# A change to a kernel

A Trainium2 kernel in raw Bass. Each change is traced through the code before it is run; then its result is given, and at the end why.

## The inputs

From the reference program:

~~~python
kernel_name = 'mk_lm_tower_d1_tok_ids256_r4_cce5fc'
~~~

The reference program's inputs, by name, type and shape:

~~~text
x: int32 [128, 128]
L0_tok_emb_table: float32 [129, 64]
L0_tok_W_in: float32 [64, 64]
L0_tok_b_oah: float32 [64]
L0_attn_w_qkv: float32 [768, 64]
L0_attn_w_out: float32 [64, 256]
L0_attn_b_out: float32 [64]
L0_ffn_gamma: float32 [64]
L0_ffn_beta: float32 [64]
L0_ffn_Wr: float32 [64, 8]
L0_ffn_br: float32 [8]
L0_ffn_W1: float32 [8, 64, 128]
L0_ffn_b1: float32 [8, 128]
L0_ffn_W2: float32 [8, 128, 64]
L0_ffn_b2: float32 [8, 64]
~~~

## The kernel

This version passes the check below. Parts that the changes do not touch are left out, as marked.

~~~python
from contextlib import ExitStack
import concourse.bass as bass
from concourse import mybir
F32 = mybir.dt.float32
F32R = mybir.dt.float32r
BF16 = mybir.dt.bfloat16
I32 = mybir.dt.int32
ALU = mybir.AluOpType
ACT = mybir.ActivationFunctionType
AX = mybir.AxisListType
B, T, C = 128, 128, 64
HEADS, DH = 4, 64
E, H = 8, 128
GB = 4
NG = B // GB
GT = GB * T
VROWS = T + 1
ROW = 3 * C // 2 + C
SCALE = DH ** -0.5
EPS_LN = 1e-5
EPS_NRM = 1e-12
BIG = 3.0e38
def live(unit, count=NG):
    return not isinstance(unit, int) or 0 <= unit < count
def ge(eng, sem, value):
    if not isinstance(value, int) or value > 0:
        eng.wait_ge(sem, value)
def build_program(nc, x, emb_ext, w_in_t, b_oah, w_qkv, w_out_t, b_out, gamma, beta, w_r, b_r,
                  w1, b1_t, w2, b2, out):
    with ExitStack() as ctx:
        def sb(name, shape, dt=F32):
            return ctx.enter_context(nc.sbuf_tensor(name, shape, dt))
        def ps(name):
            return ctx.enter_context(nc.psum_tensor(name, [128, 512], F32))
        def sem(name):
            return ctx.enter_context(nc.semaphore(name))
        def ring(name, shape, dt=F32, n=2):
            return [sb(f"{name}{i}", shape, dt) for i in range(n)]
# ... lines 39 to 55 left out
        w_in_sb = sb("w_in_sb", [C, C])
        b_oah_bc = sb("b_oah_bc", [128, C])
        b_out_bc = sb("b_out_bc", [128, C])
        qkv = sb("qkv", [DH, 3 * HEADS, 2, C])
        wo = sb("wo", [DH, HEADS, C])
# ... lines 61 to 74 left out
        descend = sb("descend", [128, GB, E])
        resid = sb("resid", [T, B, C])
        ids = ring("ids", [128, GT], I32)
        pe_rows = ring("pe_rows", [T, GB, ROW])
# ... lines 79 to 84 left out
        rcnt = ring("rcnt", [T, GB])
        h0 = ring("h0", [T, GB, C])
        hcur = ring("hcur", [T, GB, C])
        hsum = ring("hsum", [T, GB])
        nmean = ring("nmean", [T, GB])
# ... lines 90 to 95 left out
        xdiag = ring("xdiag", [128, GB, 2, T])
        xs = ring("xs", [128, GT], F32R)
        z = [ring(f"z{p}", [128, GT]) for p in range(2)]
        u = ring("u", [T, GB, HEADS, C + 1])
        nmax = ring("nmax", [T, HEADS])
        prob = ring("prob", [T, HEADS, T])
        probT = ring("probT", [T, HEADS, T])
        rden = ring("rden", [T, HEADS])
        onorm = ring("onorm", [T, 2, HEADS, C])
        attn = ring("attn", [T, 2, C])
        xT = ring("xT", [128, GT])
        xs2 = ring("xs2", [128, GT], F32R)
        lg = ring("lg", [T, GB, E])
        top = ring("top", [T, GB])
        top2 = ring("top2", [T, GB])
        eq = ring("eq", [T, GB, E])
        rank = ring("rank", [T, GB, E])
        best = ring("best", [T, GB])
        hot1 = ring("hot1", [T, GB, E])
# ... lines 115 to 117 left out
        th = ring("th", [T, GB])
        half = sb("half", [T, GB])
        whalf = ring("whalf", [T, GB])
        wfirst = ring("wfirst", [T, GB])
# ... lines 122 to 130 left out
        table = nc.dram_tensor("table", (256, ROW), F32, kind="Internal").ap()
        S = [ps("psS0"), ps("psS1")]
        PT = [ps("psT0"), ps("psT1")]
        O = [ps("psO0"), ps("psO1")]
        M = [ps("psM0"), ps("psM1")]
        s_ld_x, s_ld_emb, s_ld_att, s_ld_ffn = (sem(n) for n in ("ld_x", "ld_emb", "ld_att", "ld_ffn"))
        s_const, s_zero, s_one = sem("const"), sem("zero"), sem("one")
        s_causal = sem("causal_done")
        s_xflt, s_xT, s_keyT, s_len, s_start, s_startf = (sem(n) for n in ("xflt", "xTd", "keyT", "len", "start", "startf"))
        s_emb, s_table, s_e0, s_n0, s_nrm0 = (sem(n) for n in ("emb", "tabled", "e0", "n0", "nrm0d"))
        s_fold, s_split, s_w1 = sem("fold"), sem("split"), sem("w1split")
        s_b2z = sem("b2z")
        s_ids = [sem("ids_a"), sem("ids_b")]
        s_rows = [sem("rows_a"), sem("rows_b")]
        (s_rel, pe_n2, s_n2, s_n2g, s_rn, pe_p1, s_p1s, pe_o1, s_cnt, s_rcnt, s_h0, s_h, s_hsum, s_nmean,
         s_xc, s_sq, s_vsum, s_var, s_rstd, s_xn, s_base_h) = (
            sem(f"a_{n}") for n in ("rel", "pe_n2", "n2", "n2g", "rn", "pe_p1", "p1s", "pe_o1", "cnt", "rcnt", "h0",
                                    "h", "hsum", "nmean", "xc", "sq", "vsum", "var", "rstd", "xn", "base_h"))
        (pe_d, s_xdiag, s_xhi, s_xs, pe_z, s_z, pe_u01, pe_u23, s_u01, s_u23) = (
            sem(f"a_{n}") for n in ("pe_d", "xdiag", "xhi", "xs", "pe_z", "z", "pe_u01", "pe_u23", "u01", "u23"))
        (pe_dots, s_nmax, s_exp, pe_t, s_pt, pe_v, s_rden, s_on, s_attn, s_h1) = (
            sem(f"a_{n}") for n in ("pe_dots", "nmax", "exp", "pe_t", "pt", "pe_v", "rden", "on", "attn", "h1"))
        (b_hsum, b_nmean, b_xc, b_sq, b_vsum, b_var, b_rstd, b_xn, bpe_d, b_xT, b_xhi, b_xs) = (
            sem(f"b_{n}") for n in ("hsum", "nmean", "xc", "sq", "vsum", "var", "rstd", "xn", "pe_d", "xT", "xhi", "xs"))
        (bpe_lg, b_lg, b_top, b_eq, b_rank, b_best, b_hot1, b_rest, b_top2, b_eq2, b_rank2, b_best2, b_hot2,
         b_gap, b_th, b_wfirst, b_hdif, b_hmul, b_w, bpe_wT, b_wT, bpe_yb, b_base) = (
            sem(f"b_{n}") for n in ("pe_lg", "lg", "top", "eq", "rank", "best", "hot1", "rest", "top2", "eq2", "rank2",
                                    "best2", "hot2", "gap", "th", "wfirst", "hdif", "hmul", "w", "pe_wT", "wT",
                                    "pe_yb", "base"))
        (bpe_l1, b_gelu, bpe_y, b_prod, b_moe, b_final) = (
            sem(f"b_{n}") for n in ("pe_l1", "gelu", "pe_y", "prod", "moe", "out"))
        b_whalf = sem("b_whalf")
        s_store = [sem("store_a"), sem("store_b")]
        block = ctx.enter_context(nc.Block())
        ids_flat = x.rearrange("b t -> (b t)")
        LOOP_A = (4, 30)
        STEPS_A = NG + 2
        LOOP_B = (4, 32)
        STEPS_B = NG + 3
        def sweep(eng, step, loop, steps):
            for k in range(loop[0]):
                step(k, k % 2)
            with eng.Fori(loop[0] // 2, loop[1] // 2) as i:
                step(2 * i, 0)
                step(2 * i + 1, 1)
            for k in range(loop[1], steps):
                step(k, k % 2)
        @block.sync
        def _(sp):
# ... lines 180 to 185 left out
            sp.dma_start(w_in_sb[:], w_in_t).then_inc(s_ld_att, 16)
            sp.dma_start(b_oah_bc[:], b_oah.partition_broadcast(128)).then_inc(s_ld_att, 16)
            sp.dma_start(b_out_bc[:], b_out.partition_broadcast(128)).then_inc(s_ld_att, 16)
            sp.wait_ge(s_emb, 1)
            sp.dma_start(table.rearrange("(c p) n -> p c n", p=128), emb_tab[:]).then_inc(s_table, 16)
            sp.wait_ge(s_table, 16)
            sp.wait_ge(s_start, 1)
            def step(k, par):
                ge(sp, s_rel, k - 1)
                sp.dma_start(ids[par][:], ids_flat[bass.ds(k * GT, GT)].partition_broadcast(128)) \
                  .then_inc(s_ids[par], 16)
                ge(sp, pe_p1, k - 1)
                for b in range(GB):
                    first = sp.value_load(start_i[0:1, bass.ds(k * GB + b, 1)], min_val=0, max_val=T)
                    sp.dma_start(pe_rows[par][:, b, :], table[bass.ds(first, T), :]).then_inc(s_rows[par], 16)
            sweep(sp, step, (2, NG), NG)
            def store(k, par):
                ge(sp, b_final, k + 1)
                sp.dma_start(out[bass.ds(k * GB, GB)].rearrange("b t c -> t b c"), yout[par][:]) \
                  .then_inc(s_store[par], 16)
            sweep(sp, store, (2, NG), NG)
# ... lines 207 to 209 left out
        def _(pool):
# ... lines 211 to 225 left out
            for d in range(2):
                pool.dma_start(gamma2[d * C:d * C + C], gamma.unsqueeze(1)).then_inc(s_ld_ffn, 16)
                pool.dma_start(beta2[d * C:d * C + C], beta.unsqueeze(1)).then_inc(s_ld_ffn, 16)
            pool.wait_ge(s_b2z, 1)
            for b in range(GB):
                pool.dma_start(b2_diag[b * E:b * E + E, b * C:b * C + C], b2).then_inc(s_ld_ffn, 16)
            pool.wait_ge(s_split, 1)
            pool.wait_ge(s_ld_att, 96)
            def add_pair(m_attn, col, par):
                ge(pool, s_attn, m_attn + 1)
                dst = resid[:, bass.ds(col, 2), :]
                pool.tensor_tensor(dst, dst, attn[par][:], ALU.add).then_inc(s_h1, 1)
            def step(k, par):
                a = k - 2
                if live(k):
                    ge(pool, s_p1s, k - 1)
                    pool.wait_ge(s_n2g, k + 1)
                    pool.tensor_tensor(rn[par][:], n2g[par][:], minus_half[0:C, :], ALU.pow).then_inc(s_rn, 1)
                if live(a - 1):
                    add_pair(2 * (a - 1) + 1, (a - 1) * GB + 2, 1)
                if live(k):
                    pool.wait_ge(s_nmean, k + 1)
                    ge(pool, s_xn, k - 1)
                    pool.tensor_tensor(xc[par][:], hcur[par][:], nmean[par][:].unsqueeze(2).broadcast_to([T, GB, C]),
                                       ALU.add).then_inc(s_xc, 1)
                    ge(pool, s_vsum, k - 1)
                    pool.wait_ge(s_xc, k + 1)
                    pool.tensor_tensor(sq[par][:], xc[par][:], xc[par][:], ALU.mult).then_inc(s_sq, 1)
                    pool.tensor_tensor(resid[:, bass.ds(k * GB, GB), :], hcur[par][:],
                                       b_out_bc[:].unsqueeze(1).broadcast_to([T, GB, C]), ALU.add).then_inc(s_base_h, 1)
                    pool.wait_ge(s_var, k + 1)
                    pool.tensor_tensor(rstd[par][:], var[par][:], minus_half[:], ALU.pow).then_inc(s_rstd, 1)
                if live(a):
                    ge(pool, s_base_h, a + 1)
                    add_pair(2 * a, a * GB, 0)
            sweep(pool, step, LOOP_A, STEPS_A + 1)
            def expert_step(k, par):
                opp = 1 - par
                if live(k - 2):
                    g = k - 2
                    pool.wait_ge(b_th, g + 1)
                    pool.tensor_tensor(whalf[par][:], th[par][:], half[:], ALU.mult).then_inc(b_whalf, 1)
                    pool.wait_ge(b_whalf, g + 1)
                    ge(pool, b_hmul, g - 1)
                    pool.tensor_tensor(wfirst[par][:], whalf[par][:], half[:], ALU.add).then_inc(b_wfirst, 1)
                    pool.wait_ge(b_hot2, g + 1)
                    pool.tensor_tensor(hdif[par][:], hot1[par][:], hot2[par][:], ALU.subtract).then_inc(b_hdif, 1)
                    pool.wait_ge(b_hdif, g + 1)
                    pool.wait_ge(b_wfirst, g + 1)
                    pool.tensor_tensor(hmul[par][:], hdif[par][:],
                                       wfirst[par][:].unsqueeze(2).broadcast_to([T, GB, E]), ALU.mult).then_inc(b_hmul, 1)
                    ge(pool, b_prod, 4 * (g - 1))
                    ge(pool, bpe_wT, g - 1)
                    pool.wait_ge(b_hmul, g + 1)
                    pool.tensor_tensor(wfull[par][:], hmul[par][:], hot2[par][:], ALU.add).then_inc(b_w, 1)
                if live(k):
                    pool.wait_ge(b_nmean, k + 1)
                    ge(pool, b_xn, k - 1)
                    pool.tensor_tensor(xc[par][:], resid[:, bass.ds(k * GB, GB), :],
                                       nmean[par][:].unsqueeze(2).broadcast_to([T, GB, C]), ALU.add).then_inc(b_xc, 1)
                    ge(pool, b_vsum, k - 1)
                    pool.wait_ge(b_xc, k + 1)
# ... lines 288 to 291 left out
                if live(k - 3):
# ... lines 293 to 295 left out
                    ge(pool, s_store[opp], 8 * (g - opp))
                    pool.tensor_tensor(yout[opp][:], moe[opp][:], base[opp][:], ALU.add).then_inc(b_final, 1)
            pool.wait_ge(s_xn, NG)
            sweep(pool, expert_step, LOOP_B, STEPS_B)
        @block.tensor
        def _(pe):
            pe.wait_ge(s_const, 1)
            pe.wait_ge(s_xflt, 1)
            pe.transpose(M[0][:, 0:B], x_flt[:], ident[:]).then_inc(s_xT, 1)
            pe.wait_ge(s_keyT, 2)
            pe.matmul(M[1][0:1, 0:B], ones_col[:], maskT[:], start=True, stop=True).then_inc(s_len, 1)
            pe.wait_ge(s_startf, 1)
            pe.wait_ge(s_e0, 1)
            pe.matmul(O[0][0:C, 0:B], emb0_sq[:], start_f[:], start=True, stop=True).then_inc(s_n0, 1)
            pe.wait_ge(s_ld_att, 96)
            for h in range(HEADS):
                pe.matmul(S[0][:, h * C:h * C + C], qkv[:, h, :, :], qkv[:, HEADS + h, 0, :], start=True, stop=True)
            for h in range(HEADS):
                last = pe.matmul(S[1][:, h * C:h * C + C], qkv[:, 2 * HEADS + h, :, :], wo[:, h, :],
                                 start=True, stop=True)
            last.then_inc(s_fold, 1)
            pe.wait_ge(s_split, 1)
            pe.wait_ge(s_nrm0, 1)
            def dots(s, b, par, a):
                q = b % 2
                if b == 0:
                    ge(pe, s_z, a + 1)
                ge(pe, s_exp, s - 1)
                for p in range(2):
                    last = pe.matmul(S[q][:, 2 * p * T:2 * p * T + 2 * T], z[p][par][:, b * T:b * T + T],
                                     xdiag[par][:, b, :, :], start=True, stop=True)
                last.then_inc(pe_dots, 1)
            def turn(s, q):
                ge(pe, s_exp, s + 1)
                ge(pe, s_pt, s - 1)
                for h in range(HEADS):
                    last = pe.transpose(PT[q][:, h * T:h * T + T], prob[q][:, h, :], ident[:])
                last.then_inc(pe_t, 1)
            def weigh(s, b, par, g):
                q = b % 2
                if b == 0:
                    ge(pe, s_u01, g + 1)
                    ge(pe, s_u23, g + 1)
                ge(pe, s_pt, s + 1)
                ge(pe, s_on, s - 1)
                for h in range(HEADS):
                    last = pe.matmul(O[q][:, h * (C + 1):(h + 1) * (C + 1)], probT[q][:, h, :], u[par][:, b, h, :],
                                     start=True, stop=True)
                last.then_inc(pe_v, 1)
            def step(k, par):
                a, opp = k - 2, 1 - par
                if live(a):
                    dots(4 * a, 0, par, a)
                if live(k):
                    rows = pe_rows[par][:].bitcast(BF16)
                    pe.wait_ge(s_rows[par], 32 * (k - par) + 64)
                    ge(pe, s_u01, k - 1)
                    for b in range(GB):
                        last = pe.matmul(M[1][0:C, b:b + 1], pe_rows[par][:, b, 3 * C // 2:ROW],
                                         maskT[:, bass.ds(k * GB + b, 1)], start=True, stop=True)
                    last.then_inc(pe_n2, 1)
                    pe.wait_ge(s_rel, k + 1)
                    ge(pe, s_u23, k - 1)
                    for b in range(GB):
                        for part in range(3):
                            last = pe.matmul(M[0][0:C, b * T:b * T + T], rows[:, b, part * C:part * C + C],
                                             rel[par][:, b, :], start=(part == 0), stop=(part == 2))
                    last.then_inc(pe_p1, 1)
                if live(a - 1):
                    turn(4 * a - 1, 1)
                    weigh(4 * a - 2, 2, opp, a - 1)
                if live(a):
                    dots(4 * a + 1, 1, par, a)
# ... lines 369 to 374 left out
                if live(a):
                    turn(4 * a, 0)
                if live(k):
                    pe.wait_ge(s_p1s, k + 1)
                    for b in range(GB):
                        pe.matmul(M[0][:, GB * C + b:GB * C + b + 1], rel[par][:, b, :], ones_bf[:], start=True, stop=True)
                    for b in range(GB):
                        last = pe.matmul(M[0][:, b * C:b * C + C], p1s[par][:, b * T:b * T + T], w_in_sb[:],
                                         start=True, stop=True)
                    last.then_inc(pe_o1, 1)
                if live(a - 1):
                    weigh(4 * a - 1, 3, opp, a - 1)
                if live(a):
                    dots(4 * a + 2, 2, par, a)
                if live(k - 1):
                    pe.wait_ge(s_xs, k)
                    pe.wait_ge(s_xdiag, k)
                    ge(pe, s_h0, k + 1 if live(k) else 0)
                    for p in range(2):
                        bank = M[1 - p]
                        pe.matmul(bank[:], m_hi[:, p * 2 * C:(p + 1) * 2 * C], xs[opp][:], start=True, stop=False)
                        last = pe.matmul(bank[:], m_lo[:, p * 2 * C:(p + 1) * 2 * C], xs[opp][:], start=False, stop=True)
                    last.then_inc(pe_z, 1)
                if live(a):
                    turn(4 * a + 1, 1)
                    weigh(4 * a, 0, par, a)
                if live(a):
                    dots(4 * a + 3, 3, par, a)
                if live(k - 1):
                    pe.wait_ge(s_z, k)
                    for half, done in ((0, pe_u01), (1, pe_u23)):
                        bank = M[1 - half]
                        for b in range(2):
                            tok = (2 * half + b) * T
                            dst = bank[:, b * HEADS * C:(b + 1) * HEADS * C]
                            pe.matmul(dst, xs[opp][:, tok:tok + T], n_hi[:], start=True, stop=False)
                            last = pe.matmul(dst, xs[opp][:, tok:tok + T], n_lo[:], start=False, stop=True)
                        last.then_inc(done, 1)
                if live(a):
                    turn(4 * a + 2, 0)
                    weigh(4 * a + 1, 1, par, a)
            sweep(pe, step, LOOP_A, STEPS_A + 1)
            pe.wait_ge(s_exp, B)
            pe.wait_ge(s_pt, B)
            pe.wait_ge(s_on, B)
            pe.wait_ge(s_u01, NG)
            pe.wait_ge(s_u23, NG)
            pe.wait_ge(s_ld_ffn, 16 * (10 + GB))
            pe.wait_ge(s_w1, 2)
# ... lines 424 to 467 left out
        def _(act):
            def exps(s, q):
                ge(act, s_nmax, s + 1)
                ge(act, pe_t, s - 1)
                for h in range(HEADS):
                    last = act.activation(prob[q][:, h, :], S[q][:, h * T:h * T + T], ACT.Exp, bias=nmax[q][:, h:h + 1])
                last.then_inc(s_exp, 1)
            def take_turned(s, q):
                ge(act, pe_t, s + 1)
                ge(act, pe_v, s - 1)
                act.copy(probT[q][:], PT[q][:].rearrange("p (h i) -> p h i", h=HEADS)).then_inc(s_pt, 1)
            act.wait_ge(s_split, 1)
            def step(k, par):
                a, opp = k - 2, 1 - par
                if live(a):
                    exps(4 * a, 0)
                if live(a - 1):
                    take_turned(4 * a - 1, 1)
                if live(a):
                    exps(4 * a + 1, 1)
                if live(k - 1):
                    act.wait_ge(pe_d, k)
                    ge(act, pe_dots, 4 * (k - 2))
                    ge(act, s_xs, k - 2)
                    src = M[1][:].rearrange("p (b t) -> p b t", b=GB)
                    act.copy(xdiag[opp][0:C, :, 0, :], src[0:C])
                    act.copy(xdiag[opp][C:128, :, 1, :], src[C:128]).then_inc(s_xdiag, 1)
                if live(a):
                    take_turned(4 * a, 0)
                if live(a):
                    exps(4 * a + 2, 0)
                if live(k - 1):
                    act.wait_ge(pe_z, k)
                    ge(act, pe_dots, 4 * (k - 2))
                    act.copy(z[0][opp][:], M[1][:])
                    act.copy(z[1][opp][:], M[0][:]).then_inc(s_z, 1)
                if live(a):
                    take_turned(4 * a + 1, 1)
                if live(a):
                    exps(4 * a + 3, 1)
                if live(k - 1):
                    act.wait_ge(pe_u01, k)
                    ge(act, pe_v, 4 * (k - 2))
                    act.copy(u[opp][:, 0:2, :, 0:C], M[1][:].rearrange("p (b h c) -> p b h c", b=2, h=HEADS)) \
                       .then_inc(s_u01, 1)
                if live(a):
                    take_turned(4 * a + 2, 0)
            sweep(act, step, LOOP_A, STEPS_A + 1)
            act.wait_ge(s_ld_ffn, 16 * (10 + GB))
            def expert_step(k, par):
                opp = 1 - par
                for e in range(E):
                    if live(k - 2):
                        g, n = k - 2, 8 * (k - 2) + e
                        act.wait_ge(bpe_l1, n + 1)
# ... lines 523 to 535 left out
                    if e == 3 and live(k - 2):
                        act.wait_ge(bpe_wT, k - 1)
                        ge(act, bpe_yb, k - 3)
                        act.copy(wT[par][:], Wb[0:GB * E, 256:256 + T]).then_inc(b_wT, 1)
            L, Dp, Wb = S, PT[0], M[0]
            sweep(act, expert_step, LOOP_B, STEPS_B)
        @block.vector
        def _(dve):
            dve.memset(ones_col[:], 1.0)
            dve.memset(ones_bf[:], 1.0)
            dve.memset(minus_half[:], -0.5)
            dve.memset(half[:], 0.5)
            dve.memset(emb_tab[:], 0.0)
            for r in range(2):
# ... lines 550 to 558 left out
            dve.wait_ge(s_xT, 1)
            dve.tensor_scalar(maskT[:], M[0][:, 0:B], 0.0, None, ALU.not_equal).then_inc(s_keyT, 1)
            dve.tensor_scalar(key[:], M[0][:, 0:B], 0.0, -0.5, ALU.is_equal, ALU.mult).then_inc(s_keyT, 1)
            dve.wait_ge(s_keyT, 2)
            dve.tensor_tensor(key[:], key[:], M[0][:, 0:B], ALU.add).then_inc(s_keyT, 1)
            dve.wait_ge(s_len, 1)
            dve.tensor_scalar(start_f[:], M[1][0:1, 0:B], -1.0, float(T), ALU.mult, ALU.add).then_inc(s_startf, 1)
            dve.wait_ge(s_startf, 1)
            dve.tensor_copy(start_i[:], start_f[:]).then_inc(s_start, 1)
            chain = s_emb_chain = sem("emb_chain")
            dve.wait_ge(s_ld_emb, 32)
            dve.tensor_tensor(emb0_sq[:], emb0[:], emb0[:], ALU.mult).then_inc(s_e0, 1)
# ... lines 571 to 583 left out
            dve.wait_ge(s_fold, 1)
            dve.tensor_scalar(m_hi[:], S[0][:, 0:HEADS * C], SCALE, None, ALU.mult)
            dve.tensor_copy(n_hi[:], S[1][:, 0:HEADS * C]).then_inc(chain, 1)
            dve.wait_ge(chain, 5)
            dve.scalar_tensor_tensor(m_lo[0:C], S[0][0:C, 0:HEADS * C], SCALE, m_hi[0:C].bitcast(F32), ALU.mult, ALU.subtract)
            dve.tensor_tensor(n_lo[0:C], S[1][0:C, 0:HEADS * C], n_hi[0:C].bitcast(F32), ALU.subtract).then_inc(s_split, 1)
            def relation(k, par):
                dve.wait_ge(s_ids[par], 8 * (k - par) + 16)
                ge(dve, pe_o1, k - 1)
                for b in range(GB):
                    last = dve.scalar_tensor_tensor(rel[par][:, b, :], ids[par][:, b * T:b * T + T],
                                                    key[:, bass.ds(k * GB + b, 1)], causal[:], ALU.is_equal, ALU.mult)
                last.then_inc(s_rel, 1)
            def maxima(s, q):
                ge(dve, pe_dots, s + 1)
                ge(dve, s_exp, s - 1)
                dve.tensor_reduce(nmax[q][:], S[q][:].rearrange("p (h j) -> p h j", h=HEADS), AX.X, ALU.max,
                                  negate=True).then_inc(s_nmax, 1)
            def combine(s, b):
                q, m, half = b % 2, b // 2, b % 2
                pair = None
                ge(dve, pe_v, s + 1)
                src = O[q][:, 0:HEADS * (C + 1)].rearrange("p (h c) -> p h c", h=HEADS)
                ge(dve, s_on, s - 1)
                dve.reciprocal(rden[q][:], src[:, :, C]).then_inc(s_rden, 1)
                ge(dve, s_rden, s + 1)
                dve.tensor_tensor(onorm[m][:, half], src[:, :, 0:C], rden[q][:].unsqueeze(2).broadcast_to([T, HEADS, C]),
                                  ALU.mult).then_inc(s_on, 1)
            def add_heads(pair, m, s):
                ge(dve, s_on, s + 1)
                ge(dve, s_h1, pair - 1)
                dve.tensor_reduce(attn[m][:], onorm[m][:].rearrange("p b h c -> p b c h"), AX.X, ALU.add).then_inc(s_attn, 1)
            dve.wait_ge(s_causal, 1)
            dve.wait_ge(s_keyT, 3)
            relation(0, 0)
            def step(k, par):
                a, opp = k - 2, 1 - par
                if live(a):
                    maxima(4 * a, 0)
                if live(k):
                    dve.wait_ge(pe_n2, k + 1)
                    dve.tensor_tensor(n2[par][:], M[1][0:C, 0:GB], nrm0[:, bass.ds(k * GB, GB)], ALU.add).then_inc(s_n2, 1)
                    ge(dve, s_rn, k - 1)
                    dve.wait_ge(s_n2, k + 1)
                    dve.tensor_scalar(n2g[par][:], n2[par][:], EPS_NRM ** 2, None, ALU.max).then_inc(s_n2g, 1)
                if live(a - 1):
                    combine(4 * a - 2, 2)
                if live(k):
                    dve.wait_ge(pe_p1, k + 1)
                    dve.wait_ge(s_rn, k + 1)
                    ge(dve, pe_o1, k - 1)
                    dve.tensor_tensor(p1s[par][:].rearrange("p (b t) -> p b t", b=GB),
                                      M[0][0:C, :].rearrange("p (b t) -> p b t", b=GB),
                                      rn[par][:].unsqueeze(2).broadcast_to([C, GB, T]), ALU.mult).then_inc(s_p1s, 1)
                if live(a):
                    maxima(4 * a + 1, 1)
                if live(a - 1):
                    combine(4 * a - 1, 3)
                    add_heads(2 * (a - 1) + 1, 1, 4 * a - 1)
                if live(k - 1):
                    dve.wait_ge(s_xdiag, k)
                    ge(dve, pe_u23, k - 2)
                    xs_v = xs[opp][:].rearrange("p (b t) -> p b t", b=GB)
                    dve.tensor_copy(xs_v[C:128], xdiag[opp][C:128, :, 1, :]).then_inc(s_xhi, 1)
                    dve.tensor_copy(xs_v[0:C], xdiag[opp][0:C, :, 0, :])
                    dve.wait_ge(s_xhi, k)
                    dve.tensor_tensor(xs_v[C:128], xdiag[opp][C:128, :, 1, :], xs_v[C:128].bitcast(F32),
                                      ALU.subtract).then_inc(s_xs, 1)
                if live(k):
                    dve.wait_ge(pe_o1, k + 1)
                    ge(dve, s_rcnt, k - 1)
                    dve.tensor_scalar(cnt[par][:], M[0][:, GB * C:GB * C + GB], 1.0, None, ALU.max).then_inc(s_cnt, 1)
                    dve.wait_ge(s_cnt, k + 1)
                    ge(dve, s_h0, k - 1)
                    dve.reciprocal(rcnt[par][:], cnt[par][:]).then_inc(s_rcnt, 1)
                    dve.wait_ge(s_rcnt, k + 1)
                    ge(dve, s_h, k - 1)
                    dve.tensor_tensor(h0[par][:], M[0][:, 0:GB * C].rearrange("p (b c) -> p b c", b=GB),
                                      rcnt[par][:].unsqueeze(2).broadcast_to([T, GB, C]), ALU.mult).then_inc(s_h0, 1)
                    dve.wait_ge(s_h0, k + 1)
                    ge(dve, s_base_h, k - 1)
                    dve.tensor_tensor(hcur[par][:], h0[par][:], b_oah_bc[:].unsqueeze(1).broadcast_to([T, GB, C]),
                                      ALU.add).then_inc(s_h, 1)
                if live(a):
                    maxima(4 * a + 2, 0)
                if live(k):
                    dve.wait_ge(s_h, k + 1)
                    ge(dve, s_nmean, k - 1)
                    dve.tensor_reduce(hsum[par][:], hcur[par][:], AX.X, ALU.add).then_inc(s_hsum, 1)
                    dve.wait_ge(s_hsum, k + 1)
                    ge(dve, s_xc, k - 1)
                    dve.tensor_scalar(nmean[par][:], hsum[par][:], -1.0 / C, None, ALU.mult).then_inc(s_nmean, 1)
                if live(a):
                    combine(4 * a, 0)
                if live(a):
                    maxima(4 * a + 3, 1)
                if live(k + 1):
                    relation(k + 1, opp)
                if live(k):
                    dve.wait_ge(s_sq, k + 1)
                    ge(dve, s_var, k - 1)
                    dve.tensor_reduce(vsum[par][:], sq[par][:], AX.X, ALU.add).then_inc(s_vsum, 1)
                    ge(dve, s_rstd, k - 1)
                    dve.wait_ge(s_vsum, k + 1)
                    dve.tensor_scalar(var[par][:], vsum[par][:], 1.0 / C, EPS_LN, ALU.mult, ALU.add).then_inc(s_var, 1)
                if live(a):
                    combine(4 * a + 1, 1)
                    add_heads(2 * a, 0, 4 * a + 1)
                if live(k - 1):
                    dve.wait_ge(pe_u23, k)
                    ge(dve, pe_v, 4 * (k - 2))
                    dve.tensor_copy(u[opp][:, 2:4, :, 0:C], M[0][:].rearrange("p (b h c) -> p b h c", b=2, h=HEADS)) \
                       .then_inc(s_u23, 1)
                if live(k):
                    dve.wait_ge(s_rstd, k + 1)
                    ge(dve, pe_d, k - 1)
                    dve.tensor_tensor(xn[par][:], xc[par][:].unsqueeze(2).broadcast_to([T, GB, 2, C]),
                                      rstd[par][:].unsqueeze(2).unsqueeze(3).broadcast_to([T, GB, 2, C]),
                                      ALU.mult).then_inc(s_xn, 1)
            sweep(dve, step, LOOP_A, STEPS_A + 1)
            dve.wait_ge(s_ld_ffn, 16 * (10 + GB))
            dve.tensor_copy(w1_hi[:], w1_f[:]).then_inc(s_w1, 1)
# ... lines 706 to 710 left out
            def bcast(t, n):
                return t[:].unsqueeze(2).broadcast_to([T, GB, n])
            def route(g, r):
                dve.wait_ge(bpe_lg, g + 1)
                ge(dve, b_rest, g - 1)
                dve.tensor_tensor(lg[r][:], Lg[:, 0:GB * E].rearrange("p (b e) -> p b e", b=GB),
                                  br_bc[:].unsqueeze(1).broadcast_to([T, GB, E]), ALU.add).then_inc(b_lg, 1)
                dve.wait_ge(b_lg, g + 1)
                ge(dve, b_gap, g - 1)
                dve.tensor_reduce(top[r][:], lg[r][:], AX.X, ALU.max).then_inc(b_top, 1)
                dve.wait_ge(b_top, g + 1)
                ge(dve, b_rank2, g - 1)
# ... lines 723 to 726 left out
                dve.wait_ge(b_rank, g + 1)
                dve.tensor_reduce(best[r][:], rank[r][:], AX.X, ALU.max).then_inc(b_best, 1)
                dve.wait_ge(b_best, g + 1)
                ge(dve, b_hdif, g - 1)
                dve.tensor_tensor(hot1[r][:], rank[r][:], bcast(best[r], E), ALU.is_equal).then_inc(b_hot1, 1)
                dve.wait_ge(b_hot1, g + 1)
                ge(dve, b_eq2, g - 1)
                dve.scalar_tensor_tensor(rest[r][:], hot1[r][:], -BIG, lg[r][:], ALU.mult, ALU.add).then_inc(b_rest, 1)
                dve.wait_ge(b_rest, g + 1)
                dve.tensor_reduce(top2[r][:], rest[r][:], AX.X, ALU.max).then_inc(b_top2, 1)
                dve.wait_ge(b_top2, g + 1)
                dve.tensor_tensor(eq[r][:], rest[r][:], bcast(top2[r], E), ALU.is_equal).then_inc(b_eq2, 1)
# ... lines 739 to 742 left out
                dve.wait_ge(b_rank2, g + 1)
                dve.tensor_reduce(best[r][:], rank[r][:], AX.X, ALU.max).then_inc(b_best2, 1)
                dve.wait_ge(b_best2, g + 1)
                ge(dve, b_w, g - 1)
                dve.tensor_tensor(hot2[r][:], rank[r][:], bcast(best[r], E), ALU.is_equal).then_inc(b_hot2, 1)
            def mix(g, b, r):
                s, q = 4 * g + b, b % 2
                dve.wait_ge(bpe_y, s + 1)
                dve.wait_ge(b_w, g + 1)
                ge(dve, b_moe, s - 1)
                dve.tensor_tensor(prod[q][:], Y[q][:].rearrange("p (e c) -> p e c", e=E),
                                  wfull[r][:, b, :].unsqueeze(2).broadcast_to([T, E, C]), ALU.mult).then_inc(b_prod, 1)
                dve.wait_ge(b_prod, s + 1)
                if b == 0:
                    ge(dve, b_final, g - 1)
                dve.tensor_reduce(moe[r][:, b, :], prod[q][:].rearrange("p e c -> p c e"), AX.X, ALU.add) \
                   .then_inc(b_moe, 1)
            def expert_step(k, par):
                opp = 1 - par
                if live(k):
                    dve.wait_ge(s_h1, 2 * (k + 1) if isinstance(k, int) else 2 * k + 2)
                    ge(dve, b_nmean, k - 1)
                    dve.tensor_reduce(hsum[par][:], resid[:, bass.ds(k * GB, GB), :], AX.X, ALU.add).then_inc(b_hsum, 1)
                    dve.wait_ge(b_hsum, k + 1)
                    ge(dve, b_xc, k - 1)
                    dve.tensor_scalar(nmean[par][:], hsum[par][:], -1.0 / C, None, ALU.mult).then_inc(b_nmean, 1)
                if live(k - 3):
                    mix(k - 3, 0, opp)
# ... lines 771 to 779 left out
                if live(k):
                    dve.wait_ge(b_sq, k + 1)
                    ge(dve, b_var, k - 1)
                    dve.tensor_reduce(vsum[par][:], sq[par][:], AX.X, ALU.add).then_inc(b_vsum, 1)
                    ge(dve, b_rstd, k - 1)
                    dve.wait_ge(b_vsum, k + 1)
                    dve.tensor_scalar(var[par][:], vsum[par][:], (1.0 + EPS_LN) / C, EPS_LN ** 2, ALU.mult, ALU.add) \
                       .then_inc(b_var, 1)
                if live(k - 1):
# ... lines 789 to 791 left out
                if live(k):
                    dve.wait_ge(b_rstd, k + 1)
                    ge(dve, bpe_d, k - 1)
                    dve.tensor_tensor(xn[par][:], xc[par][:].unsqueeze(2).broadcast_to([T, GB, 2, C]),
                                      rstd[par][:].unsqueeze(2).unsqueeze(3).broadcast_to([T, GB, 2, C]),
                                      ALU.mult).then_inc(b_xn, 1)
                if live(k - 3):
                    mix(k - 3, 3, opp)
                if live(k - 2):
                    dve.wait_ge(bpe_yb, k - 1)
                    ge(dve, b_final, k - 3)
                    dve.tensor_tensor(base[par][:], Wb[:, 0:GB * C].rearrange("p (b c) -> p b c", b=GB),
                                      resid[:, bass.ds((k - 2) * GB, GB), :], ALU.add).then_inc(b_base, 1)
            sweep(dve, expert_step, LOOP_B, STEPS_B)
def kernel(x, L0_tok_emb_table, L0_tok_W_in, L0_tok_b_oah, L0_attn_w_qkv, L0_attn_w_out, L0_attn_b_out,
# ... lines 807 to 820 left out
    args = [nc.dram_tensor(name, a.shape, mybir.dt.from_np(a.dtype), kind="ExternalInput").ap()
            for name, a in arrays.items()]
    out = nc.dram_tensor("out", (B, T, C), F32, kind="ExternalOutput").ap()
# ... lines 824 to 827 left out
~~~

## The check

Each version is built for the chip and then run in the instruction-level simulator with its race detector on. The run must end, and the outputs must be finite and agree with the reference within bounds. A version can fail by a data race, a semaphore race, a deadlock, NaN or inf, wrong values, a read of memory that it has not written, or a refusal by the build. The simulator fills memory that was never written with NaN and refuses most reads of bytes that still belong to an earlier tile.

## Change 1, to the kernel above

~~~diff
--- before.py
+++ after.py
@@ -102,6 +102,7 @@
         probT = ring("probT", [T, HEADS, T])
         rden = ring("rden", [T, HEADS])
         onorm = ring("onorm", [T, 2, HEADS, C])
+        heads2 = ring("heads2", [T, 2, 2, C])
         attn = ring("attn", [T, 2, C])
         xT = ring("xT", [128, GT])
         xs2 = ring("xs2", [128, GT], F32R)
@@ -159,6 +160,7 @@
                                     "pe_yb", "base"))
         (bpe_l1, b_gelu, bpe_y, b_prod, b_moe, b_final) = (
             sem(f"b_{n}") for n in ("pe_l1", "gelu", "pe_y", "prod", "moe", "out"))
+        s_heads2 = sem("a_heads2")
         b_whalf = sem("b_whalf")
         s_store = [sem("store_a"), sem("store_b")]
         block = ctx.enter_context(nc.Block())
@@ -232,7 +234,15 @@
             pool.wait_ge(s_split, 1)
             pool.wait_ge(s_ld_att, 96)
             def add_pair(m_attn, col, par):
-                ge(pool, s_attn, m_attn + 1)
+                ge(pool, s_on, 2 * m_attn + 2)
+                ge(pool, s_attn, m_attn - 1)
+                pool.tensor_tensor(heads2[par][:], onorm[par][:, :, 0:2, :], onorm[par][:, :, 2:4, :], ALU.add) \
+                    .then_inc(s_heads2, 1)
+                pool.wait_ge(s_heads2, m_attn + 1)
+                ge(pool, s_h1, m_attn - 1)
+                pool.tensor_tensor(attn[par][:], heads2[par][:, :, 0, :], heads2[par][:, :, 1, :], ALU.add) \
+                    .then_inc(s_attn, 1)
+                pool.wait_ge(s_attn, m_attn + 1)
                 dst = resid[:, bass.ds(col, 2), :]
                 pool.tensor_tensor(dst, dst, attn[par][:], ALU.add).then_inc(s_h1, 1)
             def step(k, par):
@@ -244,6 +254,14 @@
                 if live(a - 1):
                     add_pair(2 * (a - 1) + 1, (a - 1) * GB + 2, 1)
                 if live(k):
+                    pool.wait_ge(s_h0, k + 1)
+                    ge(pool, s_hsum, k - 1)
+                    ge(pool, s_base_h, k - 1)
+                    pool.tensor_tensor(hcur[par][:], h0[par][:], b_oah_bc[:].unsqueeze(1).broadcast_to([T, GB, C]),
+                                       ALU.add).then_inc(s_h, 1)
+                    pool.wait_ge(s_h, k + 1)
+                    pool.tensor_tensor(resid[:, bass.ds(k * GB, GB), :], hcur[par][:],
+                                       b_out_bc[:].unsqueeze(1).broadcast_to([T, GB, C]), ALU.add).then_inc(s_base_h, 1)
                     pool.wait_ge(s_nmean, k + 1)
                     ge(pool, s_xn, k - 1)
                     pool.tensor_tensor(xc[par][:], hcur[par][:], nmean[par][:].unsqueeze(2).broadcast_to([T, GB, C]),
@@ -251,8 +269,6 @@
                     ge(pool, s_vsum, k - 1)
                     pool.wait_ge(s_xc, k + 1)
                     pool.tensor_tensor(sq[par][:], xc[par][:], xc[par][:], ALU.mult).then_inc(s_sq, 1)
-                    pool.tensor_tensor(resid[:, bass.ds(k * GB, GB), :], hcur[par][:],
-                                       b_out_bc[:].unsqueeze(1).broadcast_to([T, GB, C]), ALU.add).then_inc(s_base_h, 1)
                     pool.wait_ge(s_var, k + 1)
                     pool.tensor_tensor(rstd[par][:], var[par][:], minus_half[:], ALU.pow).then_inc(s_rstd, 1)
                 if live(a):
@@ -386,6 +402,7 @@
                     weigh(4 * a - 1, 3, opp, a - 1)
                 if live(a):
                     dots(4 * a + 2, 2, par, a)
+                    turn(4 * a + 1, 1)
                 if live(k - 1):
                     pe.wait_ge(s_xs, k)
                     pe.wait_ge(s_xdiag, k)
@@ -396,7 +413,6 @@
                         last = pe.matmul(bank[:], m_lo[:, p * 2 * C:(p + 1) * 2 * C], xs[opp][:], start=False, stop=True)
                     last.then_inc(pe_z, 1)
                 if live(a):
-                    turn(4 * a + 1, 1)
                     weigh(4 * a, 0, par, a)
                 if live(a):
                     dots(4 * a + 3, 3, par, a)
@@ -483,8 +499,6 @@
                     exps(4 * a, 0)
                 if live(a - 1):
                     take_turned(4 * a - 1, 1)
-                if live(a):
-                    exps(4 * a + 1, 1)
                 if live(k - 1):
                     act.wait_ge(pe_d, k)
                     ge(act, pe_dots, 4 * (k - 2))
@@ -493,6 +507,8 @@
                     act.copy(xdiag[opp][0:C, :, 0, :], src[0:C])
                     act.copy(xdiag[opp][C:128, :, 1, :], src[C:128]).then_inc(s_xdiag, 1)
                 if live(a):
+                    exps(4 * a + 1, 1)
+                if live(a):
                     take_turned(4 * a, 0)
                 if live(a):
                     exps(4 * a + 2, 0)
@@ -510,6 +526,9 @@
                     ge(act, pe_v, 4 * (k - 2))
                     act.copy(u[opp][:, 0:2, :, 0:C], M[1][:].rearrange("p (b h c) -> p b h c", b=2, h=HEADS)) \
                        .then_inc(s_u01, 1)
+                    act.wait_ge(pe_u23, k)
+                    act.copy(u[opp][:, 2:4, :, 0:C], M[0][:].rearrange("p (b h c) -> p b h c", b=2, h=HEADS)) \
+                       .then_inc(s_u23, 1)
                 if live(a):
                     take_turned(4 * a + 2, 0)
             sweep(act, step, LOOP_A, STEPS_A + 1)
@@ -599,20 +618,17 @@
                 ge(dve, s_exp, s - 1)
                 dve.tensor_reduce(nmax[q][:], S[q][:].rearrange("p (h j) -> p h j", h=HEADS), AX.X, ALU.max,
                                   negate=True).then_inc(s_nmax, 1)
-            def combine(s, b):
+            def combine(s, b, freed):
                 q, m, half = b % 2, b // 2, b % 2
-                pair = None
                 ge(dve, pe_v, s + 1)
                 src = O[q][:, 0:HEADS * (C + 1)].rearrange("p (h c) -> p h c", h=HEADS)
                 ge(dve, s_on, s - 1)
+                if half == 0:
+                    ge(dve, s_heads2, freed)
                 dve.reciprocal(rden[q][:], src[:, :, C]).then_inc(s_rden, 1)
                 ge(dve, s_rden, s + 1)
                 dve.tensor_tensor(onorm[m][:, half], src[:, :, 0:C], rden[q][:].unsqueeze(2).broadcast_to([T, HEADS, C]),
                                   ALU.mult).then_inc(s_on, 1)
-            def add_heads(pair, m, s):
-                ge(dve, s_on, s + 1)
-                ge(dve, s_h1, pair - 1)
-                dve.tensor_reduce(attn[m][:], onorm[m][:].rearrange("p b h c -> p b c h"), AX.X, ALU.add).then_inc(s_attn, 1)
             dve.wait_ge(s_causal, 1)
             dve.wait_ge(s_keyT, 3)
             relation(0, 0)
@@ -627,7 +643,9 @@
                     dve.wait_ge(s_n2, k + 1)
                     dve.tensor_scalar(n2g[par][:], n2[par][:], EPS_NRM ** 2, None, ALU.max).then_inc(s_n2g, 1)
                 if live(a - 1):
-                    combine(4 * a - 2, 2)
+                    combine(4 * a - 2, 2, 2 * a - 2)
+                if live(k + 1):
+                    relation(k + 1, opp)
                 if live(k):
                     dve.wait_ge(pe_p1, k + 1)
                     dve.wait_ge(s_rn, k + 1)
@@ -638,8 +656,7 @@
                 if live(a):
                     maxima(4 * a + 1, 1)
                 if live(a - 1):
-                    combine(4 * a - 1, 3)
-                    add_heads(2 * (a - 1) + 1, 1, 4 * a - 1)
+                    combine(4 * a - 1, 3, 0)
                 if live(k - 1):
                     dve.wait_ge(s_xdiag, k)
                     ge(dve, pe_u23, k - 2)
@@ -660,10 +677,6 @@
                     ge(dve, s_h, k - 1)
                     dve.tensor_tensor(h0[par][:], M[0][:, 0:GB * C].rearrange("p (b c) -> p b c", b=GB),
                                       rcnt[par][:].unsqueeze(2).broadcast_to([T, GB, C]), ALU.mult).then_inc(s_h0, 1)
-                    dve.wait_ge(s_h0, k + 1)
-                    ge(dve, s_base_h, k - 1)
-                    dve.tensor_tensor(hcur[par][:], h0[par][:], b_oah_bc[:].unsqueeze(1).broadcast_to([T, GB, C]),
-                                      ALU.add).then_inc(s_h, 1)
                 if live(a):
                     maxima(4 * a + 2, 0)
                 if live(k):
@@ -674,11 +687,9 @@
                     ge(dve, s_xc, k - 1)
                     dve.tensor_scalar(nmean[par][:], hsum[par][:], -1.0 / C, None, ALU.mult).then_inc(s_nmean, 1)
                 if live(a):
-                    combine(4 * a, 0)
+                    combine(4 * a, 0, 2 * a - 1)
                 if live(a):
                     maxima(4 * a + 3, 1)
-                if live(k + 1):
-                    relation(k + 1, opp)
                 if live(k):
                     dve.wait_ge(s_sq, k + 1)
                     ge(dve, s_var, k - 1)
@@ -687,13 +698,7 @@
                     dve.wait_ge(s_vsum, k + 1)
                     dve.tensor_scalar(var[par][:], vsum[par][:], 1.0 / C, EPS_LN, ALU.mult, ALU.add).then_inc(s_var, 1)
                 if live(a):
-                    combine(4 * a + 1, 1)
-                    add_heads(2 * a, 0, 4 * a + 1)
-                if live(k - 1):
-                    dve.wait_ge(pe_u23, k)
-                    ge(dve, pe_v, 4 * (k - 2))
-                    dve.tensor_copy(u[opp][:, 2:4, :, 0:C], M[0][:].rearrange("p (b h c) -> p b h c", b=2, h=HEADS)) \
-                       .then_inc(s_u23, 1)
+                    combine(4 * a + 1, 1, 0)
                 if live(k):
                     dve.wait_ge(s_rstd, k + 1)
                     ge(dve, pe_d, k - 1)
~~~

### Trace

1. Hunks in order.
- New ring `heads2`, two buffers of [T, 2, 2, C]. New semaphore `s_heads2`.
- `add_pair` on pool: reads `onorm`, writes `heads2`, then `attn`, then adds into `resid`; increments `s_heads2`, `s_attn`, `s_h1`.
- pool `step`: gains the `hcur` add (`s_h`); the `resid` base write (`s_base_h`) moves ahead of `xc`.
- PE: `turn(4a+1,1)` moves ahead of the `pe_z` block.
- ACT: `exps(4a+1,1)` moves after the `xdiag` copies; ACT takes the `u[:,2:4]` copy from M[0] (`s_u23`).
- DVE: `combine` gains `freed`; `add_heads`, the `hcur` add and the `u` copy go; `relation(k+1)` moves before `p1s`.

2. Space and operands. One `heads2` buffer is 2·2·64·4 = 1024 bytes per partition, so the ring adds 2048. The full total cannot be formed because allocations are left out, but the growth is small. All new pool operands (`onorm`, `heads2`, `attn`, `h0`, `b_oah_bc`, `hcur`) are in SBUF; the Trainium skill says GpSimd cannot touch PSUM, and none of these is PSUM. The M[0] read went to ACT, which may read PSUM, and its access shape is that of the existing `u01` copy. `heads2[par]` is written in full before `heads2[par][:, :, 0, :]` is read, with `pool.wait_ge(s_heads2, m_attn + 1)` between.

3. Pair counting. Pool step k has a = k-2 and runs pair 2a-1, then 2a. Step 2 runs pair 0, step 3 pairs 1 and 2, step 4 pairs 3 and 4, step 34 pair 63 only. The order is monotone, so `s_heads2`, `s_attn` and `s_h1` reach m+1 after pair m. Pair m needs combines 2m and 2m+1: `ge(pool, s_on, 2 * m_attn + 2)`. For pair 63 the value is 128, and DVE does 128 combines. The buffer is right too: b=0,1 write `onorm[0]` for even pairs, b=2,3 write `onorm[1]` for odd ones.

4. Can a buffer in that chain be overwritten early? `heads2[par]` was last read by pair m-2's second add, covered by `s_attn >= m-1`. `attn[par]` was last read by pair m-2's residual add, covered by `s_h1 >= m-1`. `onorm[1]` at `combine(4a-2, 2, 2a-2)` is pair 2a-1; pair 2a-3 must have been read, which is `s_heads2 >= 2a-2`. `onorm[0]` at `combine(4a, 0, 2a-1)` is pair 2a; pair 2a-2 read means `s_heads2 >= 2a-1`. At a=0 the value is -1 and at a=1 the odd call gives 0; both are skipped by `ge`, with no earlier user. The half-1 combine passes 0, yet follows the half-0 wait on the same DVE queue. The values are exact.

5. `add_heads` also took `ge(dve, s_on, s + 1)` away. Does anything else lean on it? `rden[q]` is rewritten after `ge(dve, s_on, s - 1)`, which covers its reader s-2. PE rewrites O[q] after its own `ge(pe, s_on, s - 1)`. Both keep their own waits.

6. `hcur` on pool. It reads `h0[par]` after `s_h0 >= k+1`, and `b_oah_bc` after the `s_ld_att` wait of 96. Old readers of `hcur[par]`, group k-2: DVE's `hsum` (`s_hsum >= k-1`), pool's base add (`s_base_h >= k-1`), pool's `xc`. The last is no longer implied by `s_base_h`, since base now precedes `xc`. Pool executed `pool.wait_ge(s_xc, k + 1)` in step k-2 before `sq`, so it has observed that `xc` finish. Base reads `hcur` after `pool.wait_ge(s_h, k + 1)`. On DVE, `h0[par]` is rewritten behind `ge(dve, s_h, k - 1)`, now pool's increment and exactly its reader; `hsum` still waits `s_h >= k+1`.

7. `resid`. Pair 2a follows `ge(pool, s_base_h, a + 1)`. Pair 2a-1 touches group a-1, whose base was waited for in the prior step. The two pairs use different columns. Phase B waits `s_h1 >= 2k+2`.

8. The `u` copy. ACT's second copy follows `act.wait_ge(pe_u23, k)`, and the preceding `ge(act, pe_v, 4 * (k - 2))` covers weighs of group k-3, the earlier user of `u[opp]`. PE's next write of M[0] is `p1`, behind `ge(pe, s_u23, k - 1)`; in step k+1 that means group k-1 was copied. No other engine reads M[0] in that interval, so no bank is shared. DVE lost a wait on `pe_u23`, but its rewrite of `xs[opp]` has `ge(dve, pe_u23, k - 2)`. The ones column of `u` is set up in lines left out; ACT's other half already writes the same tile after `s_split`, and PE waits `s_split` too.

9. `relation(k+1)` earlier. It overwrites `rel[opp]`, last used by group k-1's count matmuls, and waits `pe_o1 >= k`. DVE step k-1 already waited for `pe_o1 >= k`, so this cannot stall there. At k=0, `pe_o1 >= 0` is skipped and `rel[1]` is fresh. The ids DMA for k+1 needs `s_rel >= k`, met in step k-1. At k=31 `live(32)` is false.

10. Deadlock, middle step k=10, a=8, s=32. PE: `dots(32)` (done after exps 30), n2, p1, `turn(31)`, `weigh(30)`, `dots(33)` (`s_exp >= 32`), pe_d in partly unseen lines, `turn(32)`, o1, `weigh(31)`, `dots(34)`, then `turn(33)` needing `s_exp >= 34`. ACT: `exps(32)`, `take_turned(31)`, xdiag (pe_d >= 10, which PE issues before `turn(32)`), then `exps(33)`, needing `s_nmax >= 34`. DVE gives that in `maxima(33)`, after p1s and before its own wait on `s_xdiag`. `turn(33)` also needs `s_pt >= 32`, from `take_turned(31)`. Thus no cycle on the printed lines.

11. The same step onward. PE's z waits `s_xs`, `s_xdiag`, `s_h0 >= 11`; DVE reaches h0 without any current-step pool result beyond rn. DVE's `hsum` then waits pool's `s_h >= 11`; pool first does pair 15, needing `s_on >= 32`, which is `combine(31)`, earlier on DVE. `combine(31)` needs `weigh(31)`, which precedes z. `combine(32)` needs `s_heads2 >= 15`, pair 14 at the end of pool's step 9. Pool's pair 16 needs `s_on >= 34` from `combine(33)`, which DVE reaches after var with no wait on it. ACT's u23 copy needs PE's u matmuls after `s_z`, and PE then needs `exps(34)`, already done. It all drains.

12. Tail. Steps 32 to 34: step 33 has a=31 live, step 34 only a-1=31. DVE's phase B rewrite of `xn` relies on `s_xdiag >= 32` in step 32, which implies pe_d; `nmean` relies on `s_sq >= 32`, behind pool's `s_xc`. PE's phase B still waits `s_u23 >= NG`, now ACT's count. Each moved semaphore has one incrementing engine: `s_h` pool, `s_attn` pool, `s_u23` ACT.

13. Weighing: no fault stands. The riskiest new access is DVE overwriting `onorm` while pool reads it, closed by `ge(dve, s_heads2, freed)` with 2a-2 and 2a-1. Remaining doubt lies in the unseen pe_d lines and initialisation. The forecast is a pass, the summation order of the heads changing only rounding.

Verdict before the run: it passes the check (chance of passing: 90 in 100).

### Result

The version failed with a data race.

~~~text
PsumBankConflict: PSUM bank conflict (core 0): DVE READ(psM0) and the earlier PE WRITE(psM0) both use PSUM bank 6, partitions 0-31, and nothing orders them: the earlier instruction is PE instruction #50 and engine DVE is only synchronized with PE instructions through #35.
Prior Instruction I-1049 :  PE Matmult out=[dt.float32@psM0_set+384:[[512, 64], [1, 128]]] in=[dt.bfloat16@rel1_set+384:[[512, 128], [1, 128]], dt.bfloat16@pe_rows1_set+1024:[[1280, 128], [1, 64]]] start_tensor_calc=False stop_tensor_calc=False tile_size=(128, 64) tile_position=(0, 0) 
Current Instruction I-3271 : DVE TensorScalarPtr wait:S[a_pe_o1]>=1 out=[dt.float32@cnt0_set:[[4, 128], [1, 4]]] in=[dt.float32@psM0_set+256:[[512, 128], [1, 4]], 1] op0=AluOpType.max reverse0=False op1=AluOpType.bypass reverse1=False apply_transpose=False is_tensor_scalar_addr=False is_scalar_tensor_tensor=False is_tensor_tensor_scan=False negate_second_output=False  update:S[a_cnt]++1
~~~

## Trying a fix

DVE's cnt0 read of psM0, waiting `pe_o1 >= 1`, belongs to step 0. The PE write, reading `rel1` and `pe_rows1` at column 384, is group 1's `p1` matmul for b=3 in step 1. Its printed guards are `s_rel >= 2` and `s_u23 >= 0`, the latter skipped. Before the change `relation(1)` followed step 0's `cnt` and `h0` on DVE, so `s_rel >= 2` also protected M[0]. Moving `relation(k + 1, opp)` ahead of `p1s` broke that. From step 2 on, the previous step's z block has waited `s_h0 >= k`; step 0 has no z block. The repair must order `p1` after the previous group's last M[0] read, which increments `s_h0`. A direct wait on PE keeps the early `relation`. The n2 write to M[1] needs no such wait, since `s_p1s` already follows the n2 read.

~~~diff
--- before.py
+++ after.py
@@ -372,4 +372,5 @@
                     last.then_inc(pe_n2, 1)
                     pe.wait_ge(s_rel, k + 1)
+                    ge(pe, s_h0, k)
                     ge(pe, s_u23, k - 1)
                     for b in range(GB):
~~~

At step 1 PE now waits `s_h0 >= 1`; that `h0` follows the `s_cnt` wait, so both M[0] reads are over. DVE needs only step 0's `pe_o1` to get there, so no cycle forms. Later steps already had this count from the z block, and step 0 skips it. The `u` copies keep their `s_u23` guard. What remains is a second fault in the left-out `pe_d` lines or in the new pool chain, which looks unlikely. Chance of passing: 88 in 100.

The patched version passed the check.

The passing run bears out the `M[0]` hazard and shows no second fault behind it; the patched version was not run on a chip. `ge(pe, s_h0, k)` cures the fault and keeps every hunk of the change, the early `relation` included. It is new order only at step 1 and repeats a reached count later. It gives up only starting step 1's `p1` before `h0[0]` is done. In the message the write and the read of `rel1` are at offset 384; the read of `pe_rows1` is at 1024, which is b=3, part 1.

## Why change 1 failed

The rule is that two engines may share a PSUM bank and quadrant only in a fixed order. It comes from the check, and the Trainium skill's PSUM page agrees: two engines that access one bank and quadrant at the same time raise `PSUM_COLLISION`. Before the change, the place of `relation` on DVE's queue supplied that order. A chip is exposed too (not run): step 1's products can also overwrite step 0's unread `pe_o1` results.

The trace in hindsight. Step 9 failed. It tested "`relation(k+1)` earlier" for `rel[opp]`, the ids and stalling, but treated `s_rel` as guarding only `rel`. It never listed what `pe.wait_ge(s_rel, k + 1)` had implied on PE.

Step 8 came close with "PE's next write of M[0] is `p1`, behind `ge(pe, s_u23, k - 1)`", yet considered only the `u` copy as reader, and not k=1, where the value is 0.

Steps 10 and 11 traced a middle step, where the z block's `s_h0` wait hides the loss. Walking PE through steps 0 and 1 would have shown it: `live(k - 1)` is false at 0, and in the failing version no printed wait on `s_h0` precedes step 1's `p1`.

Step 9 also places `s_rel >= k` "in step k-1"; `relation(k-1)` is issued in step k-2, before the move as after it, which is harmless. Step 13's remark that no fault stands is false.

To carry over. When an instruction that increments a semaphore moves earlier on its queue, list every read and write, in PSUM or SBUF, that its old position let waiting engines count as finished, and recheck the first trips, where `live` and `ge` drop the other waits.
